# A change to a kernel

A Trainium2 kernel in Tile for eight cores. Each change is traced through the code before it is run; then its result is given, and at the end why.

## The inputs

From the reference program:

~~~python
kernel_name = 'mk_perceiver_d1_seqx_r4_036f2e'
~~~

The reference program's inputs, by name, type and shape, before any split over the cores:

~~~text
x: bfloat16 [1, 128, 512]
ctx_2048: bfloat16 [1, 12544, 512]
mask_BxSxS2_ff0: bfloat16 [1, 128, 12544]
L0_xattn_wq: bfloat16 [512, 512]
L0_xattn_bq: bfloat16 [512]
L0_xattn_wk: bfloat16 [512, 512]
L0_xattn_bk: bfloat16 [512]
L0_xattn_wv: bfloat16 [512, 512]
L0_xattn_bv: bfloat16 [512]
L0_xattn_wo: bfloat16 [512, 512]
L0_xattn_bo: bfloat16 [512]
L0_attn_Wq: bfloat16 [512, 256]
L0_attn_Wk: bfloat16 [512, 256]
L0_attn_Wkg1: bfloat16 [512, 16]
L0_attn_Wkg2: bfloat16 [16, 256]
L0_attn_bkg2: bfloat16 [256]
L0_attn_Wv: bfloat16 [512, 512]
L0_attn_Wg: bfloat16 [512, 512]
L0_attn_bg: bfloat16 [512]
L0_attn_Wo: bfloat16 [512, 512]
L0_ffn_gate_w: bfloat16 [16, 512]
L0_ffn_wg: bfloat16 [16, 512, 256]
L0_ffn_wu: bfloat16 [16, 512, 256]
L0_ffn_wd: bfloat16 [16, 256, 512]
~~~

## The kernel

This version passes the check below. Parts that the changes do not touch are left out, as marked.

~~~python
from contextlib import ExitStack
import concourse.bass as bass
import concourse.tile as tile
from concourse import mybir
F32 = mybir.dt.float32
BF16 = mybir.dt.bfloat16
ALU = mybir.AluOpType
ACTF = mybir.ActivationFunctionType
AX = mybir.AxisListType
ENG = mybir.EngineType
MAGIC = 12582912.0
SHIFT = 50.0
NK = 1568
NT = 13
KT = [(i * 128, 128) for i in range(12)] + [(1536, 32)]
LEAD = 4
GROUPS = [list(range(8))]
A8 = ("core_a", "core_b", "hbm")
SET_EXPLN = "natural_log_exp_and_others"
SET_TANH = "exp_and_others"
def input_shard_spec():
    return {
# ... lines 23 to 36 left out
def kernel(tc: tile.TileContext, ins: dict, outs: list) -> None:
    nc = tc.nc
    V, S, P, G = nc.vector, nc.scalar, nc.tensor, nc.gpsimd
    SY = nc.sync
    out = outs[0]
    pid = nc.partition_id()
    with ExitStack() as es:
# ... lines 44 to 51 left out
        def ct(shape, dt, name):
            if name not in made:
                made[name] = const.tile(shape, dt, name=name)
            return made[name]
        rot = {"i": 0, "wide": True}
        def ps(shape, dt):
            if rot["wide"]:
                rot["i"] += 1
                k = rot["i"] % 8
                if k < 4:
                    return s_pool.tile(shape, dt, name="pt", tag=f"s{k}")
                if k < 6:
                    return o_pool.tile(shape, dt, name="pt", tag=f"o{k - 4}")
            return wk_ps.tile(shape, dt, name="pt", tag="w")
        x_bf = ct([128, 512], BF16, "x_bf")
        wn = {nm: ct([128, 4, 512], BF16, nm + "_n") for nm in ("wq", "wo")}
# ... lines 68 to 74 left out
        def load_w(eng, nm):
            eng.dma_start(wn[nm][:], ins["L0_xattn_" + nm].rearrange("(a p) c -> p a c", p=128))
        def load_ctxT(a, b):
            t = ct([128, 4, b - a], BF16, f"ctxT{a}")
            SY.dma_start_transpose(t[:], ctx[a:b, :])
            cparts.append((a, b, t))
        def cT(k0, n):
            for a, b, t in cparts:
                if a <= k0 < b:
                    return t[:, :, k0 - a : k0 - a + n]
# ... lines 85 to 123 left out
        ewd = ct([128, 2, 2, 512], BF16, "ewd")
# ... lines 125 to 130 left out
        G.affine_select(out=ident[:], in_=ident[:], compare_op=ALU.is_equal, fill=0.0, base=0, pattern=[[-1, 128]], channel_multiplier=1)
# ... lines 132 to 139 left out
        G.affine_select(out=triu[:], in_=triu[:], compare_op=ALU.is_ge, fill=0.0, base=0, pattern=[[1, 128]], channel_multiplier=-1)
        sel32 = ct([128, 32], BF16, "sel32")
# ... lines 142 to 155 left out
        G.affine_select(out=mask4[:], in_=mask4[:], compare_op=ALU.is_ge, fill=0.0, base=0, pattern=[[-32, 4]], channel_multiplier=1)
        G.affine_select(out=mask4[:], in_=mask4[:], compare_op=ALU.is_ge, fill=0.0, base=31, pattern=[[32, 4]], channel_multiplier=-1)
        G.tensor_tensor(qsel[:], a16[:, 0:16].unsqueeze(1).to_broadcast([128, 4, 16]), mask4[:].unsqueeze(2).to_broadcast([128, 4, 16]), ALU.mult)
        G.tensor_copy(amat[:].rearrange("p (b t) -> p b t", t=16), a16[:, 0:16].unsqueeze(1).to_broadcast([128, 8, 16]))
        def ln_stats(src, n):
            st = tmp.tile([n, 6], F32, name="lnst", tag="lnst")
            V.bn_stats(st[:], src)
            mv = tmp.tile([n, 2], F32, name="lnmv", tag="lnmv")
            V.bn_aggr(mv[:], st[:])
            rs = tmp.tile([n, 1], F32, name="lnrs", tag="lnrs")
            S.activation(rs[:], mv[:, 1:2], ACTF.Ln, bias=1e-5)
            S.activation(rs[:], rs[:], ACTF.Exp, scale=-0.5)
            return mv, rs
        def absmax(dst, src):
            V.tensor_reduce(out=dst, in_=src, axis=AX.X, op=ALU.max, apply_absolute_value=True)
        def scale_inv(s, inv):
            V.tensor_scalar(s, s, 1.0 / 127.0, 1e-8, ALU.mult, ALU.max)
            V.reciprocal(inv, s)
        def quant2(dst, t, eng=None):
            (eng or V).tensor_scalar(dst, t, MAGIC, 127.0, ALU.subtract, ALU.min)
        def evac_clip(dst, src):
            V.tensor_scalar(dst, src, -127.0, None, ALU.max)
        def transpose_w(wnat, wT, kc, ev):
            pt = ps([128, 4, 128], BF16)
            for a in range(4):
                P.transpose(pt[:, a, :], wnat[:, a, kc * 128 : (kc + 1) * 128], ident[:])
            ev(wT[:, kc, :].rearrange("p (a q) -> p a q", a=4), pt[:])
        KTt = ct([128, 4, NK], BF16, "KTt")
        em = ct([128, 13, 128], BF16, "em")
        bcol = ct([128, 8], F32, "bcol")
        def stage_em(g):
            if g < 3:
                S.activation(em[:, 4 * g : 4 * g + 4, :], mkT[:, 4 * g : 4 * g + 4, :], ACTF.Exp)
            else:
                pm = ps([128, 128], BF16)
                P.transpose(pm[:], m_tail[:].rearrange("p g k -> p (g k)"), ident[:])
                S.activation(em[:, 12, :], pm[:], ACTF.Exp)
        def mm_K(t):
            k0, n = KT[t]
            pt = ps([128, 4, 128], F32)
            for g in range(4):
                for kc in range(4):
                    P.matmul(pt[:, g, :n], wT["wk"][:, kc, g * 128 : (g + 1) * 128], cT(k0, n)[:, kc, :], start=(kc == 0), stop=(kc == 3))
            return pt
        def ev_K(t, pt, eng=None):
            k0, n = KT[t]
            if eng is S:
                for g in range(4):
                    S.activation(KTt[:, g, k0 : k0 + n], pt[:, g, :n], ACTF.Identity, bias=bcol[:, 4 + g : 5 + g])
                return
            V.tensor_tensor(KTt[:, :, k0 : k0 + n], pt[:, :, :n], bcol[:, 4:8].unsqueeze(2).to_broadcast([128, 4, n]), ALU.add)
        def mm_V(t):
            k0, n = KT[t]
            pt = ps([128, 16, 32], F32)
            P.matmul(pt[:n].rearrange("p h d -> p (h d)"), ones_r[:, :n], bvo[:, 0, :], start=True, stop=False)
            for kc in range(4):
                P.matmul(pt[:n].rearrange("p h d -> p (h d)"), cT(k0, n)[:, kc, :], wT["wv"][:, kc, :], start=False, stop=(kc == 3))
            return pt
        def ev_V(t, pt, eng=None):
            k0, n = KT[t]
            if eng is S:
                S.copy(Vt[:n, t, :, 0:32], pt[:n])
            else:
                V.tensor_tensor(Vt[:n, t, :, 0:32], pt[:n], bv_b[:n].rearrange("p (h d) -> p h d", d=32), ALU.add)
        mbad = ct([128, 4], F32, "mbad")
        msum = ct([128, 4], F32, "msum")
        mmax = ct([128, 512], BF16, "mmax")
        mcl = ct([128, 512], BF16, "mcl")
        def mask_gap(c):
            src, n = (mkT[:, 4 * c : 4 * c + 4, :].rearrange("p a q -> p (a q)"), 512) if c < 3 else (m_tail[:, 0, :], 32)
            V.tensor_scalar(mcl[:, :n], src, -40.0, -250.0, ALU.min, ALU.max)
            S.activation(mcl[:, :n], mcl[:, :n], ACTF.Square, bias=145.0, accum_out=msum[:, c : c + 1])
        def mask_max():
            mv3 = mkT[:].rearrange("p (c a) q -> p c (a q)", c=3)
            V.tensor_tensor(mmax[:], mv3[:, 0], mv3[:, 1], ALU.max)
            V.tensor_tensor(mmax[:], mmax[:], mv3[:, 2], ALU.max)
            V.tensor_tensor(mmax[:, :32], mmax[:, :32], m_tail[:, 0, :], ALU.max)
            V.tensor_reduce(out=mbad[:, 0:1], in_=mmax[:], axis=AX.X, op=ALU.max)
        pt = ps([128, 128], F32)
        for _ in range(44):
            P.matmul(pt[:], ident[:], ident[:], start=True, stop=True)
        sw_o = ct([128, 4], F32, "sw_o")
        iw_o = ct([128, 4], F32, "iw_o")
        wot = ct([128, 4, 512], F32, "wot")
        woz = ct([128, 4, 512], BF16, "woz")
        sw_q = ct([128, 4], F32, "sw_q")
        iw_q = ct([128, 4], F32, "iw_q")
# ... lines 243 to 248 left out
        sx = ct([128, 1], F32, "sx")
        ix = ct([128, 1], F32, "ix")
        def wq_scale(a):
            S.activation(wqt[:, a, :], wn["wq"][:, a, :], ACTF.Copy, scale=iw_q[:, a : a + 1], bias=MAGIC)
        pK0 = mm_K(0)
        pt = ps([128, 8], BF16)
        P.transpose(pt[:], brow[:], ident[:8, :8])
        mv, rs = ln_stats(x_bf[:], 128)
        V.tensor_scalar(xn[:], x_bf[:], mv[:, 0:1], rs[:], ALU.subtract, ALU.mult)
        V.tensor_copy(bcol[:], pt[:])
        absmax(sx[:], xn[:])
        scale_inv(sx[:], ix[:])
        ev_K(0, pK0, S)
        V.tensor_scalar(xn[:], xn[:], ix[:], MAGIC, ALU.mult, ALU.add)
        quant2(xq[:], xn[:])
        for a in range(2):
            absmax(sw_q[:, a : a + 1], wn["wq"][:, a, :])
        scale_inv(sw_q[:, 0:2], iw_q[:, 0:2])
        ev_K(1, mm_K(1), S)
        ev_K(2, mm_K(2), S)
        wq_scale(0)
        wq_scale(1)
        for a in range(2, 4):
            absmax(sw_q[:, a : a + 1], wn["wq"][:, a, :])
        scale_inv(sw_q[:, 2:4], iw_q[:, 2:4])
        G.tensor_scalar(wqt[:, 2, :], wn["wq"][:, 2, :], iw_q[:, 2:3], MAGIC, ALU.mult, ALU.add)
        V.tensor_scalar(wqt[:, 3, :], wn["wq"][:, 3, :], iw_q[:, 3:4], MAGIC, ALU.mult, ALU.add)
        for a in (0, 1, 3, 2):
            quant2(wqz[:, a, :], wqt[:, a, :])
        pK3 = mm_K(3)
        pt = ps([128, 4, 128], BF16)
        for a in range(4):
            P.transpose(pt[:, a, :], xq[:, a * 128 : (a + 1) * 128], ident[:])
        evac_clip(xqT[:], pt[:])
        pt = ps([128, 128], F32)
        P.matmul(pt[:], sx[:].to_broadcast([128, 128]), identf[:], start=True, stop=True)
        V.tensor_copy(sxb[:], pt[:])
        ev_K(3, pK3, S)
        ev_V(0, mm_V(0), S)
        ev_V(1, mm_V(1), S)
        ev_V(2, mm_V(2), S)
        for kc in range(4):
            transpose_w(wqz, wT["wq"], kc, evac_clip)
        stage_em(0)
        stage_em(1)
        pV3 = mm_V(3)
        for a in range(2):
            absmax(sw_o[:, a : a + 1], wn["wo"][:, a, :])
        ev_V(3, pV3, S)
        stage_em(2)
        pq = ps([128, 4, 128], F32)
        for g in range(4):
            for kc in range(4):
                P.matmul(pq[:, g, :], wT["wq"][:, kc, g * 128 : (g + 1) * 128], xqT[:, kc, :], start=(kc == 0), stop=(kc == 3))
        qf = ct([128, 4, 128], F32, "qf")
        QT = ct([128, 4, 128], BF16, "QT")
        for g in range(4):
            V.scalar_tensor_tensor(qf[:, g, :], pq[:, g, :], sw_q[:, g : g + 1], sxb[:], ALU.mult, ALU.mult)
            S.activation(QT[:, g, :], qf[:, g, :], ACTF.Identity, bias=bcol[:, g : g + 1])
        stage_em(3)
        pK4 = mm_K(4)
        ev_K(4, pK4)
        rot["wide"] = False
        scale = float(1.0 / (32.0 ** 0.5))
        o_ps = [o_pool.tile([128, 264], F32, name=f"o_ps{i}", tag=f"o{i}") for i in range(2)]
        prs = [ct([128, 4, 4, 128], BF16, f"pr{i}") for i in range(2)]
        VB = ct([128, 4, 4, 33], BF16, "VB")
        G.tensor_copy(VB[:, :, :, 32], mask4[:].unsqueeze(1).to_broadcast([128, 4, 4]))
        def stage_PV(t):
            k0, n = KT[t]
            pr = prs[t % 2]
            for j in range(4):
                for g in range(4):
                    h = 4 * g + j
                    P.matmul(
                        o_ps[h // 8][:, (h % 8) * 33 : (h % 8) * 33 + 33],
                        pr[:, j, g, :],
                        Vt[:, t, h, :],
                        start=(t == 0 and j == 0 and g % 2 == 0),
                        stop=False,
                        skip_group_check=True,
                    )
        def tail_PV():
            for j in range(4):
                for b in range(2):
                    P.matmul(
                        o_ps[b][:].rearrange("p (g j d) -> p g j d", g=2, j=4)[:, :, j, :],
                        prT[:, j, :],
                        VB[:, j, 2 * b : 2 * b + 2, :],
                        start=False,
                        stop=(j == 3),
                        skip_group_check=True,
                    )
        def wo_inv(a):
            scale_inv(sw_o[:, a : a + 2], iw_o[:, a : a + 2])
        def wo_q1(a):
            G.tensor_scalar(wot[:, a, :], wn["wo"][:, a, :], iw_o[:, a : a + 1], MAGIC, ALU.mult, ALU.add)
        def wo_q2(a):
            quant2(woz[:, a, :], wot[:, a, :], G)
        def wo_q3(a):
            V.tensor_scalar(woz[:, a, :], woz[:, a, :], -127.0, None, ALU.max)
            SY.dma_start_transpose(wT["wo"][:, :, a * 128 : (a + 1) * 128], woz[:, a, :])
        prT = ct([128, 4, 128], BF16, "prT")
        swoq = ct([128, 128], F32, "swoq")
        xbq = ct([128, 128], F32, "xbq")
        def fill_xb():
            pt = ps([128, 128], F32)
            for g in range(4):
                q = slice(32 * g, 32 * g + 32)
                P.matmul(pt[q, :], ones_r[:, 0:32], bvo[:, 1, g * 128 : (g + 1) * 128], start=True, stop=False, tile_position=(0, 32 * g))
                P.matmul(pt[q, :], selp[:], x_bf[:, g * 128 : (g + 1) * 128], start=False, stop=True, tile_position=(0, 32 * g))
            S.copy(xbq[:], pt[:])
        gateT = ct([128, 4, 16], BF16, "gateT")
        wkg = ct([128, 4, 32], BF16, "wkg")
        wkg1T = ct([16, 512], BF16, "wkg1T")
        def fill_misc1():
            pt = ps([128, 128], F32)
            for g in range(4):
                P.matmul(pt[32 * g : 32 * g + 32, :], sw_o[:, g : g + 1].to_broadcast([128, 32]), identf[:], start=True, stop=True, tile_position=(0, 32 * g))
            S.copy(swoq[:], pt[:])
        def fill_misc2():
            pt = ps([128, 4, 16], BF16)
            for a in range(4):
                P.transpose(pt[:, a, :], gate_n[:, a * 128 : (a + 1) * 128], ident[:16, :16])
            S.copy(gateT[:], pt[:])
        def fill_misc4():
            pt = ps([16, 4, 128], BF16)
            for a in range(4):
                P.transpose(pt[:, a, :], wkg1[:, a, :], ident[:])
            S.copy(wkg1T[:], pt[:].rearrange("p a c -> p (a c)"))
        def fill_misc3():
            pt = ps([128, 4, 32], F32)
            for a in range(4):
                P.matmul(pt[:, a, :], wkg1T[:, a * 128 : (a + 1) * 128], wkg2[:], start=True, stop=True)
            S.copy(wkg[:], pt[:])
        bkc = ct([32, 1], F32, "bkc")
        bgc = ct([64, 1], F32, "bgc")
        onesc = ct([128, 1], F32, "onesc")
        G.memset(onesc[:], 1.0)
        ones64 = ct([64, 1], F32, "ones64")
        G.memset(ones64[:], 1.0)
        mvv = ct([128, 4], F32, "mvv")
        def fill_small1():
            G.tensor_copy(bkc[:], bkg2[:])
            G.tensor_copy(bgc[:], bg_c[:])
            V.tensor_reduce(out=mvv[:], in_=gvg[:, :, 0, :], axis=AX.X, op=ALU.add)
            G.tensor_scalar(mvv[:], mvv[:], 1.0 / 64, None, ALU.mult)
        def fill_small2():
            G.tensor_tensor(gvg[:, :, 0, :], gvg[:, :, 0, :], mvv[:].unsqueeze(2).to_broadcast([128, 4, 64]), ALU.subtract)
        wo_inv(0)
        wo_q1(0)
        wo_q2(0)
        wo_q1(1)
        fillers = {
            0: lambda: (absmax(sw_o[:, 2:3], wn["wo"][:, 2, :]), wo_q2(1)),
            1: lambda: (absmax(sw_o[:, 3:4], wn["wo"][:, 3, :]), wo_inv(2), wo_q1(2)),
            2: lambda: (wo_q3(0), wo_q3(1), wo_q2(2)),
            3: lambda: wo_q1(3),
            4: lambda: wo_q2(3),
            5: lambda: (wo_q3(2), wo_q3(3)),
            7: fill_small1,
            8: fill_small2,
        }
        pieces = []
        def add_tile(u):
            k0, n = KT[u]
            box = {}
            def piece_K(g):
                if g == 0:
                    box["K"] = ps([128, 4, 128], F32)
                for kc in range(4):
                    P.matmul(box["K"][:, g, :n], wT["wk"][:, kc, g * 128 : (g + 1) * 128], cT(k0, n)[:, kc, :], start=(kc == 0), stop=(kc == 3))
                if g == 3:
                    return lambda: ev_K(u, box["K"])
            def piece_V(kc):
                if kc == 0:
                    box["V"] = ps([128, 16, 32], F32)
                P.matmul(box["V"][:n].rearrange("p h d -> p (h d)"), cT(k0, n)[:, kc, :], wT["wv"][:, kc, :], start=(kc == 0), stop=(kc == 3))
                if kc == 3:
                    ev_V(u, box["V"])
            def piece_VB():
                pv = ps([128, 4, 32], F32)
                for g in range(4):
                    P.matmul(pv[32 * g : 32 * g + 32].rearrange("p j d -> p (j d)"), ones_r[:, 0:32], bvo[:, 0, g * 128 : (g + 1) * 128], start=True, stop=False, tile_position=(0, 32 * g), skip_group_check=True)
                for kc in range(4):
                    for g in range(4):
                        P.matmul(pv[32 * g : 32 * g + 32].rearrange("p j d -> p (j d)"), cT(k0, n)[:, kc, :], wT["wv"][:, kc, g * 128 : (g + 1) * 128], start=False, stop=(kc == 3), tile_position=(0, 32 * g), skip_group_check=True)
                V.tensor_tensor(VB[:, :, :, 0:32], pv[:].unsqueeze(2).to_broadcast([128, 4, 4, 32]), mask4[:].unsqueeze(1).unsqueeze(3).to_broadcast([128, 4, 4, 32]), ALU.mult)
            pieces.extend([lambda g=g: piece_K(g) for g in range(4)])
            if u == NT - 1:
                pieces.append(piece_VB)
            else:
                pieces.extend([lambda k=k: piece_V(k) for k in range(4)])
        for u in range(LEAD, NT):
            add_tile(u)
        flat = pieces[4:]
        n_loop = NT - 1
        total = len(flat)
        for t in range(n_loop):
            k0, n = KT[t]
            pr = prs[t % 2]
            sps = [s_pool.tile([128, 4, 128], F32, name="pt", tag=f"s{j}") for j in range(4)]
            for g in range(4):
                for j in range(4):
                    P.matmul(sps[j][:, g, :], KTt[32 * j : 32 * j + 32, g, k0 : k0 + n], QT[32 * j : 32 * j + 32, g, :], start=True, stop=True)
            def ex(j):
                S.activation(pr[:, j], sps[j][:], ACTF.Exp, bias=-SHIFT, scale=scale)
            def mul(j):
                (G if j == 0 else V).tensor_tensor(pr[:, j], pr[:, j], em[:, t, :].unsqueeze(1).to_broadcast([n, 4, 128]), ALU.mult)
            cnt = (total * (t + 1)) // n_loop - (total * t) // n_loop
            done = {"i": 0}
            def run(upto):
                while done["i"] < cnt * upto // 4 and flat:
                    f = flat.pop(0)()
                    done["i"] += 1
                    if f:
                        f()
            ex(0)
            run(1)
# ... lines 468 to 479 left out
            if t in fillers:
                fillers[t]()
        k0, n = KT[NT - 1]
        sps = [s_pool.tile([128, 128], F32, name="pt", tag=f"s{j}") for j in range(4)]
        for g in range(4):
            for j in range(4):
                P.matmul(sps[j][32 * g : 32 * g + 32, :], KTt[32 * j : 32 * j + 32, g, k0 : k0 + n], QT[32 * j : 32 * j + 32, g, :], start=True, stop=True, tile_position=(32 * j, 32 * g), skip_group_check=True)
        for j in range(4):
            S.activation(prT[:, j, :], sps[j][:], ACTF.Exp, bias=-SHIFT, scale=scale)
        for b in range(2):
            V.tensor_tensor(prT[:, 2 * b : 2 * b + 2], prT[:, 2 * b : 2 * b + 2], em[:, 12, :].unsqueeze(1).to_broadcast([128, 2, 128]), ALU.mult)
        wtile = wk_ps.tile([128, 128], F32, name="pt", tag="w")
        def warm(n):
            for _ in range(n):
                P.matmul(wtile[:], ident[:], ident[:], start=True, stop=True, skip_group_check=True)
        stage_PV(NT - 2)
        warm(6)
        tail_PV()
        o_sb = ct([128, 528], BF16, "o_sb")
        S.activation(o_sb[:, 0:264], o_ps[0][:], ACTF.Copy, bias=1e-30)
        V.tensor_scalar(o_sb[:, 264:528], o_ps[1][:], 1e-30, None, ALU.add)
        ats.close()
        tps = es.enter_context(tc.psum_pool(name="tps", bufs=6))
        def ps(shape, dt):
            return tps.tile(shape, dt, name="pt", tag="t")
        def a2a(dst, src):
            with tc.collective(replica_groups=GROUPS, shared_outs=[dst[:]], sems=1) as cc:
                inc = cc.remote_dma_broadcast_einops(dst[:], src[:], remote_sem=cc.sems[0], rearrange="R (S t) f -> S (R t) f", sizes={"S": 8})
                cc.wait_inc(cc.sems[0], inc, acquire=[dst[:]])
        def gather(dst, src):
            with tc.collective(replica_groups=GROUPS, shared_outs=[dst[:]], sems=1) as cc:
                inc = cc.remote_dma_broadcast_einops(dst[:], src[:], remote_sem=cc.sems[0], repeat="R p f -> S p R f")
                cc.wait_inc(cc.sems[0], inc, acquire=[dst[:]])
        def quad_sum(rx, n):
            pt = ps([128, n], F32)
            for g in range(4):
                P.matmul(pt[32 * g : 32 * g + 32, :], sel32[:], rx[:, g * n : (g + 1) * n], start=True, stop=True, tile_position=(0, 32 * g))
            return pt
        def tail(safe):
            o_rx = ct([128, 528], BF16, "o_rx")
            a2a(o_rx, o_sb)
            if safe is None:
                for c in range(4):
                    mask_gap(c)
                warm(12)
            po = quad_sum(o_rx, 132)
            if safe is None:
                fill_xb()
                fill_misc1()
            warm(8)
            po = po[:].rearrange("p (h d) -> p h d", d=33)
            rl = ct([128, 4], F32, "rl")
            oo = ct([128, 128], F32, "oo")
            V.reciprocal(rl[:], po[:, :, 32])
            V.tensor_tensor(oo[:].rearrange("p (h d) -> p h d", d=32), po[:, :, 0:32], rl[:].unsqueeze(2).to_broadcast([128, 4, 32]), ALU.mult)
            so = ct([128, 1], F32, "so")
            io = ct([128, 1], F32, "io")
            so4 = ct([128, 4], F32, "so4")
            absmax(so[:], oo[:])
            V.tensor_scalar(so4[:], mask4[:], so[:], None, ALU.mult)
            pt = ps([128, 4], F32)
            P.matmul(pt[:], amat[:], so4[:], start=True, stop=True)
            if safe is None:
                fill_misc2()
                fill_misc4()
            else:
                warm(8)
            V.tensor_reduce(out=so[:], in_=pt[:], axis=AX.X, op=ALU.max)
            scale_inv(so[:], io[:])
            V.tensor_scalar(oo[:], oo[:], io[:], MAGIC, ALU.mult, ALU.add)
            oq = ct([128, 128], BF16, "oq")
            quant2(oq[:], oo[:])
            warm(8)
            oqT = ct([128, 128], BF16, "oqT")
            pt = ps([128, 128], BF16)
            P.transpose(pt[:], oq[:], ident[:])
            evac_clip(oqT[:], pt[:])
            if safe is None:
                fill_misc3()
            else:
                warm(4)
            pt = ps([128, 128], F32)
            for kc in range(4):
                for g in range(4):
                    P.matmul(pt[32 * g : 32 * g + 32, :], oqT[:, 32 * kc : 32 * kc + 32], wT["wo"][:, kc, g * 128 : (g + 1) * 128], start=(kc == 0), stop=(kc == 3), tile_position=(0, 32 * g), skip_group_check=True)
            x1 = ct([128, 128], F32, "x1")
            V.scalar_tensor_tensor(x1[:], pt[:], so[:], swoq[:], ALU.mult, ALU.mult)
            V.tensor_tensor(x1[:], x1[:], xbq[:], ALU.add)
            def ln_gather(src, nm):
                st = ct([128, 6], F32, nm + "st")
                V.bn_stats(st[:], src[:])
                st4 = ct([128, 4, 6], F32, nm + "st4")
                V.tensor_tensor(st4[:], mask4[:].unsqueeze(2).to_broadcast([128, 4, 6]), st[:].unsqueeze(1).to_broadcast([128, 4, 6]), ALU.mult)
                warm(8)
                pt = ps([128, 24], F32)
                P.matmul(pt[:], amat[:], st4[:].rearrange("p g s -> p (g s)"), start=True, stop=True)
                mv = ct([128, 2], F32, nm + "mv")
                V.bn_aggr(mv[:], pt[:])
                rs = ct([128, 1], F32, nm + "rs")
                S.activation(rs[:], mv[:, 1:2], ACTF.Ln, bias=1e-5)
                S.activation(rs[:], rs[:], ACTF.Exp, scale=-0.5)
                nrm = ct([128, 128], BF16, nm + "n")
                warm(14)
                V.tensor_scalar(nrm[:], src[:], mv[:, 0:1], rs[:], ALU.subtract, ALU.mult)
                pt = ps([128, 4, 32], BF16)
                P.transpose(pt[:].rearrange("p g u -> p (g u)"), nrm[:], ident[:])
                if nm == "n2":
                    S.preload_act_table_set(SET_TANH)
                w = 66 if nm == "n2" else 64
                snd = ct([128, w], BF16, nm + "s")
                if nm == "n2" and safe is None:
                    G.tensor_copy(snd[:, 64:66], fl[:].to_broadcast([128, 2]))
                V.tensor_copy(snd[:, 0:64].rearrange("p (g t) -> p g t", t=16), pt[:, :, 0:16])
                warm(18)
                rcv = ct([128, 8, w], BF16, nm + "r")
                gather(rcv, snd)
# ... lines 596 to 637 left out
            en = ct([32, 128], F32, "en")
            S.activation(en[:], gkc[:], ACTF.Exp, scale=-1.0 / 16)
            V.tensor_scalar(sg[:], sg[:], 3e38, None, ALU.min)
            S.activation(ep[:], gkc[:], ACTF.Exp, scale=1.0 / 16)
            qd = ct([32, 128], BF16, "qd")
            kd = ct([32, 128], BF16, "kd")
            V.scalar_tensor_tensor(kd[:], pqk[:, 1, :], 0.125, en[:], ALU.mult, ALU.mult)
            S.activation(sg[:], sg[:], ACTF.Ln, bias=1.0)
            V.tensor_tensor(qd[:], pqk[:, 0, :], ep[:], ALU.mult)
            S.activation(sg[:], sg[:], ACTF.Exp, scale=-1.0)
            vT = ct([64, 128], BF16, "vT")
            V.tensor_copy(vT[:], pv[:])
            warm(16)
            pt = ps([128, 64], BF16)
            P.transpose(pt[:], vT[:], ident[:64, :64])
            vv = ct([128, 64], BF16, "vv")
            S.copy(vv[:], pt[:])
            warm(2)
            pa = ps([128, 128], F32)
            P.matmul(pa[:], kd[:], qd[:], start=True, stop=True)
            AT = ct([128, 128], BF16, "AT")
            V.tensor_tensor(sg[:], sg[:], gg[:], ALU.mult)
            V.tensor_tensor(AT[:], pa[:], triu[:], ALU.mult)
            warm(5)
            pot = ps([64, 128], F32)
            P.matmul(pot[:], vv[:], AT[:], start=True, stop=True)
# ... lines 664 to 667 left out
            sq = ct([64, 128], F32, "sq")
            va = ct([128, 1], F32, "va")
            S.activation(sq[:], pot2[:], ACTF.Square)
            warm(4)
            px = [ps([128, 256], F32) for _ in range(2)]
            pvar = ps([128, 1], F32)
            P.matmul(pvar[:], sq[:], ones64[:], start=True, stop=True)
            for i in range(2):
                P.matmul(px[i][:], ogT[:], gwo[:, i * 256 : (i + 1) * 256], start=True, stop=True)
            S.activation(va[:], pvar[:], ACTF.Ln, bias=1e-5, scale=1.0 / 64)
            S.activation(va[:], va[:], ACTF.Exp, scale=-0.5)
            g_sb = ct([128, 512], BF16, "g_sb")
            S.activation(g_sb[:, 0:256], px[0][:], ACTF.Copy, scale=va[:])
            V.tensor_scalar(g_sb[:, 256:512], px[1][:], va[:], None, ALU.mult)
            g_rx = ct([128, 512], BF16, "g_rx")
            a2a(g_rx, g_sb)
            warm(18)
            pt = quad_sum(g_rx, 128)
            x2 = ct([128, 128], F32, "x2")
            V.tensor_tensor(x2[:], pt[:], x1[:], ALU.add)
            mT = ln_gather(x2, "n2")
            pgu = [[ps([128, 2, 128], F32) for _ in range(2)] for _ in range(2)]
            def mm_gu(e):
                for i, wt in enumerate((ewg, ewu)):
                    for hf in range(2):
                        for kc in range(4):
                            P.matmul(pgu[e][i][:, hf, :], wt[:, e, kc, hf * 128 : (hf + 1) * 128], mT[:, kc], start=(kc == 0), stop=(kc == 3))
            plg = ps([16, 128], F32)
            for kc in range(4):
                P.matmul(plg[:], gateT[:, kc, :], mT[:, kc], start=(kc == 0), stop=(kc == 3))
            lgT = ct([16, 128], F32, "lgT")
            S.copy(lgT[:], plg[:])
            mm_gu(0)
            lg = wk_ps.tile([128, 16], F32, name="pt", tag="w")
            P.transpose(lg[:], lgT[:], identf[:16, :16])
            mm_gu(1)
            th = ct([128, 2, 2, 128], F32, "th")
            aT = ct([128, 2, 2, 128], BF16, "aT")
            m8 = ct([128, 8], F32, "m8")
            nm1 = ct([128, 1], F32, "nm1")
            exg = ct([128, 16], F32, "exg")
            e12 = ct([128, 2], F32, "e12")
            zs = ct([128, 1], F32, "zs")
            den = ct([128, 1], F32, "den")
            cw = ct([128, 16], F32, "cw")
            cw2 = ct([128, 2], F32, "cw2")
            S.activation(th[:, 0], pgu[0][0][:], ACTF.Tanh, scale=0.5)
            V.max(m8[:], lg[:])
            V.tensor_scalar(nm1[:], m8[:, 0:1], -1.0, None, ALU.mult)
            V.scalar_tensor_tensor(th[:, 0], th[:, 0], 1.0, pgu[0][0][:], ALU.add, ALU.mult)
            S.activation(exg[:], lg[:], ACTF.Exp, bias=nm1[:], accum_out=zs[:])
            S.activation(e12[:], m8[:, 0:2], ACTF.Exp, bias=nm1[:], accum_out=den[:])
            V.scalar_tensor_tensor(aT[:, 0], th[:, 0], 0.5, pgu[0][1][:], ALU.mult, ALU.mult)
            py = [ps([128, 512], F32) for _ in range(2)]
            V.scalar_tensor_tensor(den[:], zs[:], 1e-20, den[:], ALU.mult, ALU.add)
            V.scalar_tensor_tensor(cw[:], lg[:], m8[:, 1:2], exg[:], ALU.is_ge, ALU.mult)
            V.reciprocal(den[:], den[:])
            for hf in range(2):
                P.matmul(py[0][:], aT[:, 0, hf, :], ewd[:, 0, hf, :], start=(hf == 0), stop=(hf == 1))
            S.activation(th[:, 1], pgu[1][0][:], ACTF.Tanh, scale=0.5)
            V.tensor_scalar(cw2[:], cw[:, bass.ds(pid * 2, 2)], den[:], None, ALU.mult)
            V.scalar_tensor_tensor(th[:, 1], th[:, 1], 1.0, pgu[1][0][:], ALU.add, ALU.mult)
            V.scalar_tensor_tensor(aT[:, 1], th[:, 1], 0.5, pgu[1][1][:], ALU.mult, ALU.mult)
            warm(3)
            for hf in range(2):
                P.matmul(py[1][:], aT[:, 1, hf, :], ewd[:, 1, hf, :], start=(hf == 0), stop=(hf == 1))
            y0 = ct([128, 512], F32, "y0")
            S.activation(y0[:], py[0][:], ACTF.Copy, scale=cw2[:, 0:1])
            y_sb = ct([128, 512], BF16, "y_sb")
            V.scalar_tensor_tensor(y_sb[:], py[1][:], cw2[:, 1:2], y0[:], ALU.mult, ALU.add)
            y_rx = ct([128, 512], BF16, "y_rx")
            pr = [ps([16, 256], F32) for _ in range(2)]
            for g in range(4):
                P.matmul(pr[g // 2][:, (g % 2) * 128 : (g % 2) * 128 + 128], qsel[:, g, :], x2[:], start=(g % 2 == 0), stop=False, skip_group_check=True)
            warm(8)
            a2a(y_rx, y_sb)
            fli = None
            if safe is None:
                fl1 = ct([128, 1], F32, "fl1")
                V.tensor_reduce(out=fl1[:], in_=made["n2r"][:, :, 64], axis=AX.X, op=ALU.max)
                pf = ps([1, 1], F32)
                P.matmul(pf[:], fl1[:], onesc[:], start=True, stop=True)
                fli = ct([1, 1], mybir.dt.int32, "fli")
                V.tensor_scalar(fli[:], pf[:], 1.0, None, ALU.min)
            for i in range(2):
                P.matmul(pr[i][:], sel32[:, 0:16], y_rx[:, i * 256 : (i + 1) * 256], start=False, stop=True, skip_group_check=True)
            r16 = ct([16, 512], BF16, "r16")
            S.copy(r16[:, 0:256], pr[0][:])
            V.tensor_copy(r16[:, 256:512], pr[1][:])
            res = ct([128, 512], BF16, "res")
            with tc.collective(replica_groups=GROUPS, shared_outs=[res[:]], sems=1) as cc:
                inc = cc.remote_dma_broadcast_einops(res[:], r16[:], remote_sem=cc.sems[0], repeat="R t f -> S (R t) f")
                cc.wait_inc(cc.sems[0], inc, acquire=[res[:]])
            SY.dma_start(out[0], res[:])
            return fli
        fli = tail(None)
        flag = nc.values_load(fli[0:1, 0:1], min_val=0, max_val=1)
        with tc.If(flag > 0):
            mask_n = ct([128, NK], BF16, "mask_n")
            SY.dma_start(mask_n[:], mask[:, :])
# ... lines 768 to 772 left out
            def score(h, k0, n):
                g, j = h // 4, h % 4
                pt = ps([128, 512], F32)
                P.matmul(pt[:, :n], QT[32 * j : 32 * j + 32, g, :], KTt[32 * j : 32 * j + 32, g, k0 : k0 + n], start=True, stop=True)
                V.scalar_tensor_tensor(sc[:, :n], pt[:, :n], scale, mask_n[:, k0 : k0 + n], ALU.mult, ALU.add)
            for h in range(16):
                for i, (k0, n) in enumerate(spans):
                    score(h, k0, n)
                    V.tensor_reduce(out=cm[:, h, i : i + 1], in_=sc[:, :n], axis=AX.X, op=ALU.max)
            mx = ct([128, 16], F32, "mx")
            V.tensor_reduce(out=mx[:], in_=cm[:], axis=AX.X, op=ALU.max)
            mxr = ct([128, 8, 16], F32, "mxr")
            gather(mxr, mx)
            V.tensor_reduce(out=mx[:], in_=mxr[:].rearrange("p r h -> p h r"), axis=AX.X, op=ALU.max)
            for h in range(16):
                po = ps([128, 33], F32)
# ... lines 789 to 805 left out
~~~

## The check

Each version is built for the chip and then run in the instruction-level simulator with its race detector on. The run must end, and the outputs must be finite and agree with the reference within bounds. A version can fail by a data race, a semaphore race, a deadlock, NaN or inf, wrong values, a read of memory that it has not written, or a refusal by the build. The simulator fills memory that was never written with NaN and refuses most reads of bytes that still belong to an earlier tile. Tile gives a tile its slot at its first write; tiles of one tag take their slots in the order in which the code first writes them, while other ready work may be reordered; a deadlock over slots is found when the kernel is built.

## Change 1, to the kernel above

~~~diff
--- before.py
+++ after.py
@@ -220,11 +220,11 @@
         mbad = ct([128, 4], F32, "mbad")
         msum = ct([128, 4], F32, "msum")
         mmax = ct([128, 512], BF16, "mmax")
-        mcl = ct([128, 512], BF16, "mcl")
+        mcl = ct([128, 4, 512], BF16, "mcl")
         def mask_gap(c):
             src, n = (mkT[:, 4 * c : 4 * c + 4, :].rearrange("p a q -> p (a q)"), 512) if c < 3 else (m_tail[:, 0, :], 32)
-            V.tensor_scalar(mcl[:, :n], src, -40.0, -250.0, ALU.min, ALU.max)
-            S.activation(mcl[:, :n], mcl[:, :n], ACTF.Square, bias=145.0, accum_out=msum[:, c : c + 1])
+            V.tensor_scalar(mcl[:, c, :n], src, -40.0, -250.0, ALU.min, ALU.max)
+            S.activation(mcl[:, c, :n], mcl[:, c, :n], ACTF.Square, bias=145.0, accum_out=msum[:, c : c + 1])
         def mask_max():
             mv3 = mkT[:].rearrange("p (c a) q -> p c (a q)", c=3)
             V.tensor_tensor(mmax[:], mv3[:, 0], mv3[:, 1], ALU.max)
@@ -255,7 +255,7 @@
         P.transpose(pt[:], brow[:], ident[:8, :8])
         mv, rs = ln_stats(x_bf[:], 128)
         V.tensor_scalar(xn[:], x_bf[:], mv[:, 0:1], rs[:], ALU.subtract, ALU.mult)
-        V.tensor_copy(bcol[:], pt[:])
+        S.copy(bcol[:], pt[:])
         absmax(sx[:], xn[:])
         scale_inv(sx[:], ix[:])
         ev_K(0, pK0, S)
@@ -286,28 +286,25 @@
         ev_K(3, pK3, S)
         ev_V(0, mm_V(0), S)
         ev_V(1, mm_V(1), S)
-        ev_V(2, mm_V(2), S)
         for kc in range(4):
             transpose_w(wqz, wT["wq"], kc, evac_clip)
-        stage_em(0)
-        stage_em(1)
-        pV3 = mm_V(3)
+        ev_V(2, mm_V(2), S)
         for a in range(2):
             absmax(sw_o[:, a : a + 1], wn["wo"][:, a, :])
-        ev_V(3, pV3, S)
-        stage_em(2)
+        stage_em(0)
         pq = ps([128, 4, 128], F32)
         for g in range(4):
             for kc in range(4):
                 P.matmul(pq[:, g, :], wT["wq"][:, kc, g * 128 : (g + 1) * 128], xqT[:, kc, :], start=(kc == 0), stop=(kc == 3))
+        pV3 = mm_V(3)
         qf = ct([128, 4, 128], F32, "qf")
         QT = ct([128, 4, 128], BF16, "QT")
         for g in range(4):
             V.scalar_tensor_tensor(qf[:, g, :], pq[:, g, :], sw_q[:, g : g + 1], sxb[:], ALU.mult, ALU.mult)
             S.activation(QT[:, g, :], qf[:, g, :], ACTF.Identity, bias=bcol[:, g : g + 1])
-        stage_em(3)
-        pK4 = mm_K(4)
-        ev_K(4, pK4)
+        ev_V(3, pV3, S)
+        for c in range(1, 4):
+            stage_em(c)
         rot["wide"] = False
         scale = float(1.0 / (32.0 ** 0.5))
         o_ps = [o_pool.tile([128, 264], F32, name=f"o_ps{i}", tag=f"o{i}") for i in range(2)]
@@ -344,7 +341,7 @@
         def wo_q1(a):
             G.tensor_scalar(wot[:, a, :], wn["wo"][:, a, :], iw_o[:, a : a + 1], MAGIC, ALU.mult, ALU.add)
         def wo_q2(a):
-            quant2(woz[:, a, :], wot[:, a, :], G)
+            quant2(woz[:, a, :], wot[:, a, :])
         def wo_q3(a):
             V.tensor_scalar(woz[:, a, :], woz[:, a, :], -127.0, None, ALU.max)
             SY.dma_start_transpose(wT["wo"][:, :, a * 128 : (a + 1) * 128], woz[:, a, :])
@@ -386,7 +383,7 @@
         onesc = ct([128, 1], F32, "onesc")
         G.memset(onesc[:], 1.0)
         ones64 = ct([64, 1], F32, "ones64")
-        G.memset(ones64[:], 1.0)
+        G.memset(ones64[:], 1.0 / 64)
         mvv = ct([128, 4], F32, "mvv")
         def fill_small1():
             G.tensor_copy(bkc[:], bkg2[:])
@@ -397,19 +394,19 @@
             G.tensor_tensor(gvg[:, :, 0, :], gvg[:, :, 0, :], mvv[:].unsqueeze(2).to_broadcast([128, 4, 64]), ALU.subtract)
         wo_inv(0)
         wo_q1(0)
-        wo_q2(0)
         wo_q1(1)
         fillers = {
-            0: lambda: (absmax(sw_o[:, 2:3], wn["wo"][:, 2, :]), wo_q2(1)),
-            1: lambda: (absmax(sw_o[:, 3:4], wn["wo"][:, 3, :]), wo_inv(2), wo_q1(2)),
-            2: lambda: (wo_q3(0), wo_q3(1), wo_q2(2)),
-            3: lambda: wo_q1(3),
-            4: lambda: wo_q2(3),
-            5: lambda: (wo_q3(2), wo_q3(3)),
+            0: lambda: absmax(sw_o[:, 2:3], wn["wo"][:, 2, :]),
+            1: lambda: (wo_q2(0), wo_q3(0)),
+            2: lambda: absmax(sw_o[:, 3:4], wn["wo"][:, 3, :]),
+            3: lambda: (wo_inv(2), wo_q1(2), wo_q2(1), wo_q3(1)),
+            4: lambda: (wo_q1(3), wo_q2(2)),
+            5: lambda: (wo_q3(2), wo_q2(3)),
+            6: lambda: wo_q3(3),
             7: fill_small1,
             8: fill_small2,
         }
-        pieces = []
+        flat = []
         def add_tile(u):
             k0, n = KT[u]
             box = {}
@@ -434,14 +431,14 @@
                     for g in range(4):
                         P.matmul(pv[32 * g : 32 * g + 32].rearrange("p j d -> p (j d)"), cT(k0, n)[:, kc, :], wT["wv"][:, kc, g * 128 : (g + 1) * 128], start=False, stop=(kc == 3), tile_position=(0, 32 * g), skip_group_check=True)
                 V.tensor_tensor(VB[:, :, :, 0:32], pv[:].unsqueeze(2).to_broadcast([128, 4, 4, 32]), mask4[:].unsqueeze(1).unsqueeze(3).to_broadcast([128, 4, 4, 32]), ALU.mult)
-            pieces.extend([lambda g=g: piece_K(g) for g in range(4)])
-            if u == NT - 1:
-                pieces.append(piece_VB)
-            else:
-                pieces.extend([lambda k=k: piece_V(k) for k in range(4)])
-        for u in range(LEAD, NT):
-            add_tile(u)
-        flat = pieces[4:]
+            pK = [lambda g=g: piece_K(g) for g in range(4)]
+            pV = [piece_VB] if u == NT - 1 else [lambda k=k: piece_V(k) for k in range(4)]
+            return pK, pV
+        for u in range(LEAD, 11):
+            pK, pV = add_tile(u)
+            flat += pK + pV
+        (K11, V11), (K12, V12) = add_tile(11), add_tile(12)
+        flat += K11 + K12 + V12 + V11
         n_loop = NT - 1
         total = len(flat)
         for t in range(n_loop):
@@ -455,7 +452,7 @@
                 S.activation(pr[:, j], sps[j][:], ACTF.Exp, bias=-SHIFT, scale=scale)
             def mul(j):
                 (G if j == 0 else V).tensor_tensor(pr[:, j], pr[:, j], em[:, t, :].unsqueeze(1).to_broadcast([n, 4, 128]), ALU.mult)
-            cnt = (total * (t + 1)) // n_loop - (total * t) // n_loop
+            cnt = 8 if t == 0 else ((total - 8) * (2 * t)) // 22 - ((total - 8) * (2 * t - 2)) // 22
             done = {"i": 0}
             def run(upto):
                 while done["i"] < cnt * upto // 4 and flat:
@@ -493,7 +490,6 @@
             for _ in range(n):
                 P.matmul(wtile[:], ident[:], ident[:], start=True, stop=True, skip_group_check=True)
         stage_PV(NT - 2)
-        warm(6)
         tail_PV()
         o_sb = ct([128, 528], BF16, "o_sb")
         S.activation(o_sb[:, 0:264], o_ps[0][:], ACTF.Copy, bias=1e-30)
@@ -521,7 +517,7 @@
             if safe is None:
                 for c in range(4):
                     mask_gap(c)
-                warm(12)
+                warm(26)
             po = quad_sum(o_rx, 132)
             if safe is None:
                 fill_xb()
@@ -542,14 +538,12 @@
             if safe is None:
                 fill_misc2()
                 fill_misc4()
-            else:
-                warm(8)
+            warm(8)
             V.tensor_reduce(out=so[:], in_=pt[:], axis=AX.X, op=ALU.max)
             scale_inv(so[:], io[:])
             V.tensor_scalar(oo[:], oo[:], io[:], MAGIC, ALU.mult, ALU.add)
             oq = ct([128, 128], BF16, "oq")
             quant2(oq[:], oo[:])
-            warm(8)
             oqT = ct([128, 128], BF16, "oqT")
             pt = ps([128, 128], BF16)
             P.transpose(pt[:], oq[:], ident[:])
@@ -674,7 +668,7 @@
             P.matmul(pvar[:], sq[:], ones64[:], start=True, stop=True)
             for i in range(2):
                 P.matmul(px[i][:], ogT[:], gwo[:, i * 256 : (i + 1) * 256], start=True, stop=True)
-            S.activation(va[:], pvar[:], ACTF.Ln, bias=1e-5, scale=1.0 / 64)
+            S.activation(va[:], pvar[:], ACTF.Ln, bias=1e-5)
             S.activation(va[:], va[:], ACTF.Exp, scale=-0.5)
             g_sb = ct([128, 512], BF16, "g_sb")
             S.activation(g_sb[:, 0:256], px[0][:], ACTF.Copy, scale=va[:])
@@ -718,29 +712,34 @@
             S.activation(exg[:], lg[:], ACTF.Exp, bias=nm1[:], accum_out=zs[:])
             S.activation(e12[:], m8[:, 0:2], ACTF.Exp, bias=nm1[:], accum_out=den[:])
             V.scalar_tensor_tensor(aT[:, 0], th[:, 0], 0.5, pgu[0][1][:], ALU.mult, ALU.mult)
-            py = [ps([128, 512], F32) for _ in range(2)]
+            py0 = ps([128, 512], F32)
+            py1 = [ps([128, 256], F32) for _ in range(2)]
             V.scalar_tensor_tensor(den[:], zs[:], 1e-20, den[:], ALU.mult, ALU.add)
+            for hf in range(2):
+                P.matmul(py0[:], aT[:, 0, hf, :], ewd[:, 0, hf, :], start=(hf == 0), stop=(hf == 1))
+            S.activation(th[:, 1], pgu[1][0][:], ACTF.Tanh, scale=0.5)
+            V.scalar_tensor_tensor(th[:, 1], th[:, 1], 1.0, pgu[1][0][:], ALU.add, ALU.mult)
+            V.reciprocal(den[:], den[:])
+            V.scalar_tensor_tensor(aT[:, 1], th[:, 1], 0.5, pgu[1][1][:], ALU.mult, ALU.mult)
             V.scalar_tensor_tensor(cw[:], lg[:], m8[:, 1:2], exg[:], ALU.is_ge, ALU.mult)
-            V.reciprocal(den[:], den[:])
-            for hf in range(2):
-                P.matmul(py[0][:], aT[:, 0, hf, :], ewd[:, 0, hf, :], start=(hf == 0), stop=(hf == 1))
-            S.activation(th[:, 1], pgu[1][0][:], ACTF.Tanh, scale=0.5)
             V.tensor_scalar(cw2[:], cw[:, bass.ds(pid * 2, 2)], den[:], None, ALU.mult)
-            V.scalar_tensor_tensor(th[:, 1], th[:, 1], 1.0, pgu[1][0][:], ALU.add, ALU.mult)
-            V.scalar_tensor_tensor(aT[:, 1], th[:, 1], 0.5, pgu[1][1][:], ALU.mult, ALU.mult)
+            y_sb = [ct([128, 512], BF16, f"y_sb{e}") for e in range(2)]
             warm(3)
-            for hf in range(2):
-                P.matmul(py[1][:], aT[:, 1, hf, :], ewd[:, 1, hf, :], start=(hf == 0), stop=(hf == 1))
-            y0 = ct([128, 512], F32, "y0")
-            S.activation(y0[:], py[0][:], ACTF.Copy, scale=cw2[:, 0:1])
-            y_sb = ct([128, 512], BF16, "y_sb")
-            V.scalar_tensor_tensor(y_sb[:], py[1][:], cw2[:, 1:2], y0[:], ALU.mult, ALU.add)
-            y_rx = ct([128, 512], BF16, "y_rx")
+            for i in range(2):
+                for hf in range(2):
+                    P.matmul(py1[i][:], aT[:, 1, hf, :], ewd[:, 1, hf, i * 256 : (i + 1) * 256], start=(hf == 0), stop=(hf == 1))
+            S.activation(y_sb[0][:], py0[:], ACTF.Copy, scale=cw2[:, 0:1])
+            V.tensor_scalar(y_sb[1][:, 0:256], py1[0][:], cw2[:, 1:2], None, ALU.mult)
+            S.activation(y_sb[1][:, 256:512], py1[1][:], ACTF.Copy, scale=cw2[:, 1:2])
+            y_rx = [ct([128, 512], BF16, f"y_rx{e}") for e in range(2)]
             pr = [ps([16, 256], F32) for _ in range(2)]
             for g in range(4):
                 P.matmul(pr[g // 2][:, (g % 2) * 128 : (g % 2) * 128 + 128], qsel[:, g, :], x2[:], start=(g % 2 == 0), stop=False, skip_group_check=True)
             warm(8)
-            a2a(y_rx, y_sb)
+            with tc.collective(replica_groups=GROUPS, shared_outs=[y[:] for y in y_rx], sems=2) as cc:
+                incs = [cc.remote_dma_broadcast_einops(y_rx[e][:], y_sb[e][:], remote_sem=cc.sems[e], rearrange="R (S t) f -> S (R t) f", sizes={"S": 8}) for e in range(2)]
+                for e in range(2):
+                    cc.wait_inc(cc.sems[e], incs[e], acquire=[y_rx[e][:]])
             fli = None
             if safe is None:
                 fl1 = ct([128, 1], F32, "fl1")
@@ -749,8 +748,9 @@
                 P.matmul(pf[:], fl1[:], onesc[:], start=True, stop=True)
                 fli = ct([1, 1], mybir.dt.int32, "fli")
                 V.tensor_scalar(fli[:], pf[:], 1.0, None, ALU.min)
-            for i in range(2):
-                P.matmul(pr[i][:], sel32[:, 0:16], y_rx[:, i * 256 : (i + 1) * 256], start=False, stop=True, skip_group_check=True)
+            for e in range(2):
+                for i in range(2):
+                    P.matmul(pr[i][:], sel32[:, 0:16], y_rx[e][:, i * 256 : (i + 1) * 256], start=False, stop=(e == 1), skip_group_check=True)
             r16 = ct([16, 512], BF16, "r16")
             S.copy(r16[:, 0:256], pr[0][:])
             V.tensor_copy(r16[:, 256:512], pr[1][:])
~~~

### Trace

1. Hunks in order.
 - `mcl` grows from `[128, 512]` to `[128, 4, 512]` BF16; `mask_gap` indexes it by `c`.
 - `bcol` is evacuated from PSUM by `S.copy`.
 - `ev_V(2)`, `stage_em` and `mm_V(3)` move; the early `mm_K(4)`/`ev_K(4)` goes. Wide-rotation `ps` tags shift.
 - `wo_q2` moves from G to V; `ones64` holds 1/64; the fillers are rescheduled.
 - `pieces` becomes `flat`, with tile 4's K included and the last two tiles reordered; `cnt` has a new formula.
 - `warm` calls change; `warm(6)` before `tail_PV` goes.
 - `va` loses its `1.0 / 64` scale.
 - `py` becomes `py0` plus two `py1` banks; `y_sb` and `y_rx` become pairs; one collective has two semaphores; `pr` accumulates four matmuls.

2. `mcl`. For c = 0..2 the write is `mcl[:, c, :512]`, for c = 3 `mcl[:, 3, :32]`; the Square reads exactly those elements, so no unwritten byte is read. Growth is 3 KiB per partition. The later pairs add 1 KiB each for `y_sb` and `y_rx`, while `y0` (2 KiB) disappears, so the net is 3 KiB. The other tiles are partly left out, so no total can be formed.

3. `S.copy(bcol[:], pt[:])` reads a BF16 transpose in PSUM and writes F32 to SBUF. The PSUM page of the Trainium skill lets ScalarE read any dtype there at element alignment. The first readers, `ev_K(0, pK0, S)` and QT's bias, come after it in the code, so Tile orders them.

4. The reordered prologue. Does anything read before its writer?
 - `transpose_w(wqz...)` precedes `pq`; `sw_q` and `sxb` are written earlier.
 - `sw_o[:, 0:2]` is still written before `wo_inv(0)`.
 - Vt tiles 0..3 and em groups 0..3 are all written before trip 0.
 - Can the tags cycle into a deadlock? `pV3` is allocated after `pq`, and only these two are held together. `pq` is read by the four `qf` operations, then `pV3` by `ev_V(3)`, then `stage_em(3)` takes one more tile. `pK3` spans two further `ps` calls. The rotation covers eight positions, and no retained tile waits on a later one. Closed.

5. Loop supply. Tiles 4..10 give 7·8 = 56 pieces, then K11 4, K12 4, V12 1 and V11 4: `total` = 69. Trip 0 takes 8. For later trips `((61)*(2t))//22` telescopes from 0 to 61, so the sum is 69. Cumulative counts after trips 0..11 are 8, 13, 19, 24, 30, 35, 41, 46, 52, 57, 63, 69.
 - Trip 0: pieces 0..7 are K4 and V4, long before trip 4 needs them.
 - Middle trip: K5 occupies 8..11; trip 5 starts with 30 done. K10 occupies 48..51; trip 10 starts with 57 done.
 - Trip 11 needs K11, pieces 56..59; 63 are done after trip 10.
 - K12 (60..63), V12 (64) and V11 (65..68) finish in trip 11. The tail scores, `stage_PV(NT - 2)` and `tail_PV()` are traced after the loop.
 - V10 is 52..55, finished by trip 10.
 The remaining `run` calls and the in-loop PV calls lie in lines 468 to 479, left out; with each quota reached at `upto` = 4 the counts stand.

6. Closures and banks. Each `add_tile` call has its own `box`, `k0`, `n`, and the lambdas bind `g` and `k`. A K group split across trips keeps its own bank; each g's accumulation of four kc ends before the next g's `start`. The PSUM page says `first_mm` clears bits, not data, so earlier g results survive. No filler calls `ps`, so "w" tiles succeed one another: K11, K12, VB, V11, each evacuated at its last piece. Closed.

7. Fillers, by column of wo.
 - Column 0: q1 before the loop, q2 and q3 in trip 1.
 - Column 1: q1 before, q2 and q3 in trip 3.
 - Column 2: absmax trip 0, `wo_inv(2)` trip 3, q1 trip 3, q2 trip 4, q3 trip 5.
 - Column 3: absmax trip 2, inv trip 3, q1 trip 4, q2 trip 5, q3 trip 6.
 Each reader follows its writer, and `wo_inv(2)` covers columns 2:4 after both absmaxes. `quant2` with `eng=None` falls to V: F32 SBUF in, BF16 SBUF out, legal. The transposes all stay on SY, one descriptor stream.

8. `warm(6)` removed. `wtile` now has its first write at `warm(26)`, after the first `a2a`. Could its slot be out of order or its pool closed? It uses `wk_ps`, which `lg` still uses later; its first write follows the last "w" piece and precedes `lg`. Nothing reads it. `tail_PV` still depends on `prT` and `VB` by data. Closed.

9. Variance. `ones64` = 1/64 gives pvar = Σsq/64, a power-of-two scaling, and `Ln(pvar + 1e-5)` equals the former expression. Lines 596 to 637 and 664 to 667 are left out; the printed lines show one reader of `ones64`.

10. MoE tags, `tps` bufs = 6. MoE tags aside, first writes run plg, four pgu, py0: six tiles. `py1[0]` needs one slot: plg is freed by the `lgT` copy. `py1[1]` needs pgu[0][0], freed by the first `th` product. `pr[0]` takes pgu[0][1], freed by `aT[:, 0]`. `pr[1]` takes pgu[1][0], freed by the second `th` product. `pf` takes pgu[1][1], freed by `aT[:, 1]`. Each release is a V or S operation earlier in code than the matmul that waits, depending only on earlier matmuls. No cycle.

11. Values. `den` is summed, then inverted, before `cw2`; `cw` is written before `cw2`. `py1[i]` uses `ewd[:, 1, hf, i*256...]`, 256 columns in its own bank. All 512 columns of both `y_sb` are written before sending. The sum of the experts moves into PSUM: for each `pr[i]`, g even starts and clears, g odd overwrites its clear columns, then e = 0 and e = 1 add over 256 set columns. Rounding each expert to BF16 separately costs a rounding of the same order as before.

12. Collective. Does one wait meet the other's increments? `y_rx[e]` is sent with `remote_sem=cc.sems[e]` and awaited with `cc.sems[e], incs[e]`, distinct semaphores, each acquiring its own buffer; both buffers are in `shared_outs`. The accumulating matmuls read `y_rx[e]` afterwards. In the safe repeat, the `ct` names return the same buffers, again listed in `shared_outs`. This matches the Trainium skill's DMA page: one semaphore per in-flight transfer.

13. Weighing: no fault was found. The riskiest new access is the pair of remote writes into `y_rx`, closed by `cc.wait_inc(cc.sems[e], incs[e], acquire=[y_rx[e][:]])`; the next is K11's timing, closed by 63 ≥ 60 after trip 10. The residue is 3 KiB of SBUF growth. The forecast is a pass.

Verdict before the run: it passes the check (chance of passing: 88 in 100).

### Result

The version passed the check.

## Why change 1 passed

A near version read memory that it had not written, or went out of bounds:

~~~text
concourse.bass_interp.WorkerFailure: Worker process crashed during simulation: 1 (exit code 1), 2 (exit code 1), 3 (exit code 1), 4 (exit code 1), 5 (exit code 1), 6 (exit code 1), 7 (exit code 1), 8 (exit code 1)
Worker 1 raised RuntimeError: Attempt to read data for sbuf tensor KTt_210 (id: 45) accessed memory that's uninitialized
(The other workers' errors are in this exception's `raised`, and on stderr.)
~~~

From that version to this one:

~~~diff
--- before.py
+++ after.py
@@ -407,5 +407,5 @@
             8: fill_small2,
         }
-        pieces = []
+        flat = []
         def add_tile(u):
             k0, n = KT[u]
@@ -432,12 +432,12 @@
                         P.matmul(pv[32 * g : 32 * g + 32].rearrange("p j d -> p (j d)"), cT(k0, n)[:, kc, :], wT["wv"][:, kc, g * 128 : (g + 1) * 128], start=False, stop=(kc == 3), tile_position=(0, 32 * g), skip_group_check=True)
                 V.tensor_tensor(VB[:, :, :, 0:32], pv[:].unsqueeze(2).to_broadcast([128, 4, 4, 32]), mask4[:].unsqueeze(1).unsqueeze(3).to_broadcast([128, 4, 4, 32]), ALU.mult)
-            pieces.extend([lambda g=g: piece_K(g) for g in range(4)])
-            if u == NT - 1:
-                pieces.append(piece_VB)
-            else:
-                pieces.extend([lambda k=k: piece_V(k) for k in range(4)])
-        for u in [4, 5, 6, 7, 8, 9, 12, 10, 11]:
-            add_tile(u)
-        flat = pieces
+            pK = [lambda g=g: piece_K(g) for g in range(4)]
+            pV = [piece_VB] if u == NT - 1 else [lambda k=k: piece_V(k) for k in range(4)]
+            return pK, pV
+        for u in range(LEAD, 11):
+            pK, pV = add_tile(u)
+            flat += pK + pV
+        (K11, V11), (K12, V12) = add_tile(11), add_tile(12)
+        flat += K11 + K12 + V12 + V11
         n_loop = NT - 1
         total = len(flat)
~~~

Most exposed is when `KTt` gets written for tiles 11 and 12. In trip t, `P.matmul(sps[j][:, g, :], KTt[...]...)` is issued before that trip's `run(1)`, so tile t's four K pieces and the `ev_K` returned by the last must lie within the cumulative count after trip t-1.

With `total` = 69 and the new `cnt`, those counts are 8, 13, 19, 24, 30, 35, 41, 46, 52, 57, 63, 69. `flat += K11 + K12 + V12 + V11` puts K11 at pieces 56..59: 60 are needed before trip 11 and 63 are done. K12, V12 and V11 end in trip 11; their readers follow the loop.

The near version had the same 69 pieces in the order `[4, 5, 6, 7, 8, 9, 12, 10, 11]`. Tile 12 held 48..52, K10 held 53..56 (57 needed, 57 done) and K11 held 61..64. Trip 11 needed 65 and had 63, so `ev_K(11, ...)` had not run when columns 1408 to 1535 were read. The message names `KTt` as uninitialized; it gives no column or instruction, but by these counts tile 11 is the only tile of `KTt` read before its `ev_K`. The rule, that a piece must be popped before its reader is issued, comes from the code; the refusal of unwritten bytes comes from the check as described and the message.

On a chip. No chip run of this version is shown, and a pass in the simulator leaves that open.

The trace in hindsight. The forecast was right. Step 5 decided it: its counts recompute to 8 through 69, and K11 at 56..59 is complete when 63 pieces have run. It named the exact line of risk that the near version failed on, though step 13 ranked the remote writes above it. Steps 5 and 6 rested in part on left-out lines: 468 to 479, and the pool setup for tag "w". Step 12's safe repeat is called in left-out lines, and step 9 could see only printed readers of `ones64`. The result settles, for the simulator, the open space doubt of step 2 and the slot chain of step 10.

To carry over. When work pieces are popped from one list by a per-trip quota, compare each consumer's last required piece index plus one with the cumulative quota before its trip, the last trips above all; reordering the list can break this even with the total unchanged.
